# A change to a kernel

A Trainium2 kernel in raw Bass. Each change is traced through the code before it is run; then its result is given, and at the end why.

## The inputs

From the reference program:

~~~python
kernel_name = 'mk_perceiver_d1_seqx_r2_05b1f0'
~~~

The reference program's inputs, by name, type and shape:

~~~text
x: float32 [32, 32, 512]
ctx_1024: float32 [32, 257, 512]
mask_1x1xSxS2_ik0: int32 [1, 1, 32, 257]
L0_xattn_W_q: float32 [512, 512]
L0_xattn_b_q: float32 [512]
L0_xattn_W_k: float32 [512, 512]
L0_xattn_b_k: float32 [512]
L0_xattn_W_v: float32 [512, 512]
L0_xattn_b_v: float32 [512]
L0_xattn_W_o: float32 [512, 512]
L0_xattn_b_o: float32 [512]
L0_attn_Wq: float32 [512, 512]
L0_attn_Wk: float32 [512, 512]
L0_attn_Wv: float32 [512, 512]
L0_attn_Wg: float32 [512, 512]
L0_attn_bg: float32 [512]
L0_attn_Wo: float32 [512, 512]
L0_attn_bo: float32 [512]
L0_attn_ln_gamma: float32 [512]
L0_attn_ln_beta: float32 [512]
L0_ffn_W1: float32 [2048, 512]
L0_ffn_b1: float32 [2048]
L0_ffn_W2: float32 [512, 2048]
L0_ffn_b2: float32 [512]
~~~

## The kernel

This version passes the check below. Parts that the changes do not touch are left out, as marked.

~~~python
from contextlib import ExitStack
import numpy as np
import concourse.bass as bass
from concourse import mybir
ALU = mybir.AluOpType
ACT = mybir.ActivationFunctionType
AX_X = mybir.AxisListType.X
F32 = mybir.dt.float32
F32R = mybir.dt.float32r
BF16 = mybir.dt.bfloat16
I32 = mybir.dt.int32
RADD = bass.bass_isa.ReduceOp.add
P = 128
B, S, D = 32, 32, 512
KEYS = 257
KPAD = KEYS + 1
H, DH = 16, 32
C = D // P
HG = P // DH
T = B * S // P
SPT = P // S
FF = 2048
FC = FF // P
# ... lines 24 to 29 left out
BASE = 16512
def build_block(nc, x, ctx_t, last_t, mask, head_mask, ident, decay,
                w_xq, w_xk, w_xv, w_xo, w_q, w_k, w_v, w_g, w_o, w_1, w_2,
                b_xq, b_xk, b_xv, b_xo, b_g, b_o, gamma, beta, b_1, b_2, last_values, out):
    with ExitStack() as stack:
        def sb(name, shape, dt, offset):
            return nc.alloc_sbuf_tensor_at(name, [P] + shape, dt, offset=BASE + offset)
        def pair(name, shape, offset):
            size = 4 * int(np.prod(shape))
            return [sb(f"{name}_{p}", shape, F32R, offset + size * i) for i, p in enumerate(("high", "low"))]
        def sem(name):
            return stack.enter_context(nc.semaphore(name))
        K = 1024
        X = sb("X", [T, D], F32, 0)
        w1q = sb("w1q", [C, FF], BF16, 16 * K)
        w2q = sb("w2q", [FC, D], BF16, 32 * K)
        idf = sb("idf", [P], F32, 48 * K)
        idb = sb("idb", [P], BF16, 48 * K + 512)
        small_at = 48 * K + 768
        def vec(name, shape):
            nonlocal small_at
            t = sb(name, shape, F32, small_at)
# ... lines 52 to 62 left out
        hmask = vec("hmask", [HG])
        w_sums, w_pairs = vec("w_sums", [2, C]), vec("w_pairs", [2, 2])
# ... lines 65 to 67 left out
        lastT = vec("lastT", [C, B])
        U = 51 * K
        assert small_at <= U
        R = U + 80 * K
        END = 229344 - BASE
        wk, wv = pair("wk", [C, D], U), pair("wv", [C, D], U + 16 * K)
        qT = pair("qT", [C, B * S], U + 32 * K)
        OT = sb("OT", [C, B * S], F32, U + 64 * K)
        row_xo = sb("row_xo", [D], F32, U + 64 * K)
        xT, wxq = pair("xT", [C, B * S], R), pair("wxq", [C, D], R + 32 * K)
        stage = [sb(f"stage{i}", [C, D], F32, R + 48 * K + 8 * K * i) for i in range(2)]
        xn = sb("xn", [2, D], F32, R + 64 * K)
        vlast = sb("vlast", [D], F32, R + 68 * K)
        ctxs = [pair("ctx0", [C, KPAD], R), pair("ctx1", [C, KPAD], R + 8256)]
        kT = pair("kT", [C, KPAD], R + 16512)
        at = R + 24768
# ... lines 84 to 90 stand in the diff
        probs = sb("probs", [C, KEYS], F32, at)
# ... lines 92 to 99 stand in the diff
        dec = sb("dec", [HG, C, P], F32, R + 32 * K)
        row_b1 = sb("row_b1", [FF], F32, R + 40 * K)
        row_gamma, row_beta, row_bg, row_bo, row_b2 = (
            sb(f"row_{n}", [D], F32, R + 64 * K + 2 * K * m) for m, n in enumerate(("gamma", "beta", "bg", "bo", "b2")))
        tn, rT_sb = sb("tn", [D], F32, R), sb("rT_sb", [C, P], F32, R)
        tT = pair("tT", [C, P], R + 2 * K)
        q_sb, k_sb = sb("q_sb", [D], F32, R + 6 * K), sb("k_sb", [D], F32, R + 8 * K)
        tqT, tkT = sb("tqT", [C, P], F32, R + 10 * K), sb("tkT", [C, P], F32, R + 12 * K)
        gT = pair("gT", [C, P], R + 10 * K)
        v_sb, z_sb, th_sb = (sb(n, [D], F32, R + (14 + 2 * m) * K) for m, n in enumerate(("v_sb", "z_sb", "th_sb")))
        s_sb = sb("s_sb", [HG, C, P], F32, R + 20 * K)
        r_sb, y_sb = sb("r_sb", [D], F32, R + 28 * K), sb("y_sb", [D], F32, R + 30 * K)
        h_sb, hq = sb("h_sb", [FF], F32, R + 48 * K), sb("hq", [FF], BF16, R + 56 * K)
        hqT = sb("hqT", [FC, P], BF16, R + 60 * K)
        yq, yqT = sb("yq", [D], BF16, R + 74 * K), sb("yqT", [C, P], BF16, R + 75 * K)
        assert R + 76 * K <= END
        bank = [stack.enter_context(nc.psum_tensor(f"bank{i}", [P, 512], F32)) for i in range(8)]
        bank_b = {i: bank[i][:, :].bitcast(BF16) for i in (0, 5, 6)}
        x_landed, small_landed = sem("x_landed"), sem("small_landed")
        stage_landed = [sem("stage0_landed"), sem("stage1_landed")]
        weights_high, weights_low = sem("weights_high"), sem("weights_low")
        inputs_set, exponents_set, residual_biased = sem("inputs_set"), sem("exponents_set"), sem("residual_biased")
        x_stats, x_moments, x_veps, x_rstd = sem("x_stats"), sem("x_moments"), sem("x_veps"), sem("x_rstd")
        x_scaled, x_turned, xT_high, xT_low = sem("x_scaled"), sem("x_turned"), sem("xT_high"), sem("xT_low")
        last_projected, last_kept, last_stored = sem("last_projected"), sem("last_kept"), sem("last_stored")
        q_projected, q_high, q_low = sem("q_projected"), sem("q_high"), sem("q_low")
        context_landed, context_high, context_split = sem("context_landed"), sem("context_high"), sem("context_split")
        last_landed, heads_spread = [sem("last0_landed"), sem("last1_landed")], sem("heads_spread")
        keys_projected, keys_high, keys_low = sem("keys_projected"), sem("keys_high"), sem("keys_low")
        values_projected, values_kept = sem("values_projected"), sem("values_kept")
# ... lines 130 to 136 stand in the diff
        rows_landed = sem("rows_landed")
        t_stats, t_moments, t_veps, t_rstd = sem("t_stats"), sem("t_moments"), sem("t_veps"), sem("t_rstd")
        t_scaled, t_turned, tT_high, tT_low = sem("t_scaled"), sem("t_turned"), sem("tT_high"), sem("tT_low")
        t_projected, qkv_kept = sem("t_projected"), sem("qkv_kept")
        gates_biased, tanh_ready, gates_ready = sem("gates_biased"), sem("tanh_ready"), sem("gates_ready")
        qk_turned, tqT_kept, tkT_kept = sem("qk_turned"), sem("tqT_kept"), sem("tkT_kept")
        s_ready, s_decayed, retained = sem("s_ready"), sem("s_decayed"), sem("retained")
        rT_kept, r_turned = sem("rT_kept"), sem("r_turned")
        r_stats, r_moments, r_veps, r_rstd = sem("r_stats"), sem("r_moments"), sem("r_veps"), sem("r_rstd")
        r_scaled, r_shifted, r_gated = sem("r_scaled"), sem("r_shifted"), sem("r_gated")
        g_turned, gT_high, gT_low = sem("g_turned"), sem("gT_high"), sem("gT_low")
        r_projected, r_added, t_rebiased = sem("r_projected"), sem("r_added"), sem("t_rebiased")
        y_stats, y_moments, y_veps, y_rstd = sem("y_stats"), sem("y_moments"), sem("y_veps"), sem("y_rstd")
        y_scaled, y_step, y_rounded, y_ready = sem("y_scaled"), sem("y_step"), sem("y_rounded"), sem("y_ready")
        y_turned, yT_kept = sem("y_turned"), sem("yT_kept")
        hidden, h_biased, h_active = sem("hidden"), sem("h_biased"), sem("h_active")
        h_step, h_rounded, h_ready = sem("h_step"), sem("h_rounded"), sem("h_ready")
        h_turned, hT_kept = sem("h_turned"), sem("hT_kept")
        ffn_projected, ffn_biased, out_ready, stored = (
            sem("ffn_projected"), sem("ffn_biased"), sem("out_ready"), sem("stored"))
        block = stack.enter_context(nc.Block())
        def later(n):
            return not isinstance(n, int) or n >= 1
        def hold(dve, place, signal, value):
            dve.wait_ge(signal, value)
            dve.memset(carrier[:, place:place + 1], 0.0)
        def chunked(w):
            return w.rearrange("(c p) n -> p c n", p=P)
        def product(pe, to, left, right):
            for c in range(C):
                for i, j in ((0, 0), (0, 1), (1, 0)):
                    last = pe.matmul(to, left(i, c), right(j, c), start=(c == 0 and i + j == 0),
                                     stop=(c == C - 1 and i == 1))
            return last
        staged_weights = [(w_xq, wxq), (w_xk, wk), (w_xv, wv), (w_xo, wxo)] + [
            (w, wt[n]) for w, n in ((w_q, "q"), (w_k, "k"), (w_v, "v"), (w_g, "g"), (w_o, "o"))]
        small = [(idf[:, :], ident), (bxq[:, :], b_xq), (bxk[:, :], b_xk), (bxv[:, :], b_xv),
                 (hmask[:, :], head_mask), (lastT[:, :, :], last_t.rearrange("c p b -> p c b")),
                 (row_xo[:, :], b_xo.unsqueeze(0).broadcast_to([P, D]))]
        small += [(mask_i[S * j:S * (j + 1), :], mask) for j in range(HG)]
        tail_rows = [(dec[:, :, :, :], decay), (row_b1[:, :], b_1.unsqueeze(0).broadcast_to([P, FF]))]
        tail_rows += [(r[:, :], v.unsqueeze(0).broadcast_to([P, D])) for r, v in (
            (row_gamma, gamma), (row_beta, beta), (row_bg, b_g), (row_bo, b_o), (row_b2, b_2))]
# ... lines 180 to 182 left out
        S_BANK = (5, 6, 3, 1)
        UP_BANK = (5, 6, 3, 4)
        @block.sync
        def _(sp):
            def load_weight(n):
                if n >= 2:
                    sp.wait_ge(weights_low, n - 1)
                    if n == 4:
                        sp.wait_ge(last_projected, 1)
                sp.dma_start(stage[n % 2][:, :, :], chunked(staged_weights[n][0])).then_inc(stage_landed[n % 2], 16)
            sp.dma_start(X[:, :, :], x.rearrange("(t p) d -> p t d", p=P)).then_inc(x_landed, 16)
            load_weight(0)
            load_weight(1)
            load_weight(2)
# ... lines 197 to 220 stand in the diff
                load_weight(n)
            with sp.Fori(0, T) as t:
                sp.wait_ge(out_ready, t + 1)
                sp.dma_start(out[bass.ds(t * P, P), :], X[:, bass.ds(t, 1), :].rearrange("p t d -> p (t d)")).then_inc(stored, 16)
            sp.wait_ge(stored, 16 * T)
        @block.tensor
        def _(pe):
            pe.wait_ge(small_landed, 16 * len(small))
            for t in range(T):
# ... lines 230 to 232 left out
                for c in range(C):
                    last = pe.transpose(bank[t % 2][:, c * P:(c + 1) * P], xn[:, t % 2, c * P:(c + 1) * P], idf[:, :])
                last.then_inc(x_turned, 1)
            staged_ready(pe, 2)
            for c in range(C):
                last = pe.matmul(bank[2][0:B, :], lastT[:, c, :], stage[0][:, c, :], start=(c == 0), stop=(c == C - 1))
            last.then_inc(last_projected, 1)
            pe.wait_ge(weights_low, 1)
            pe.wait_ge(xT_low, T)
            for n in range(2 * C):
                half, g = n // C, n % C
                if n >= C:
                    pe.wait_ge(q_low, n - C + 1)
                product(pe, bank[4 + n % 4][:, :], lambda i, c: wxq[i][:, c, g * P:(g + 1) * P],
                        lambda j, c: xT[j][:, c, half * 512:(half + 1) * 512]).then_inc(q_projected, 1)
            pe.wait_ge(weights_low, 3)
            def project_keys(b, par):
                pe.wait_ge(context_split, b + 1)
                for m in range(C):
                    if m == 0 and later(b):
                        pe.wait_ge(keys_low, 4 * b)
                    if m in (1, 2) and later(b):
# ... lines 255 to 257 left out
                    product(pe, bank[m % 3][:, 0:KPAD], lambda i, c: wk[i][:, c, m * P:(m + 1) * P],
                            lambda j, c: ctxs[par][j][:, c, :]).then_inc(keys_projected, 1)
            def project_values(b, par, half):
                pe.wait_ge(keys_low, 4 * b + 2 + half)
                product(pe, bank[1 + half][:, :], lambda i, c: ctxs[par][i][:, c, half * P:(half + 1) * P],
                        lambda j, c: wv[j][:, c, :]).then_inc(values_projected, 1)
            def score(b, par):
# ... lines 265 to 271 stand in the diff
                                         kT[j][:, g, :], start=(i + j == 0), stop=(i == 1))
                    last.then_inc(scores_ready, 1)
            def turn(b):
                pe.wait_ge(probs_ready, 4 * b + 4)
                for half in range(2):
                    for g in range(C):
# ... lines 278 to 314 stand in the diff
                if t >= 2:
                    pe.wait_ge(o_added, t - 1)
                product(pe, bank[t % 2][:, :], lambda i, c: oT[i][:, c, t * P:(t + 1) * P],
                        lambda j, c: wxo[j][:, c, :]).then_inc(o_projected, 1)
            pe.wait_ge(o_added, T)
            pe.wait_ge(weights_low, len(staged_weights))
            def turn_tokens(t):
                pe.wait_ge(t_scaled, t + 1)
                if later(t):
                    pe.wait_ge(gates_biased, t)
                for c in range(C):
                    last = pe.transpose(bank[2][:, c * P:(c + 1) * P], tn[:, c * P:(c + 1) * P], idf[:, :])
                last.then_inc(t_turned, 1)
            def project_tokens(t, n, ffn=True):
# ... lines 329 to 332 left out
                if n == 1 and later(t):
# ... lines 334 to 336 left out
                if n == 3 and later(t):
# ... lines 338 to 340 left out
            def turn_queries_keys(t):
                for n, source in enumerate((q_sb, k_sb)):
                    pe.wait_ge(qkv_kept, 3 * t + 1 + n)
                    for c in range(C):
                        last = pe.transpose(bank[n][:, c * P:(c + 1) * P], source[:, c * P:(c + 1) * P], idf[:, :])
                    last.then_inc(qk_turned, 1)
            def retention_scores(t):
                pe.wait_ge(tqT_kept, t + 1)
                pe.wait_ge(tkT_kept, t + 1)
                for j in range(HG):
                    if j == 2:
                        pe.wait_ge(qkv_kept, 3 * t + 3)
                    rows = slice(DH * j, DH * (j + 1))
                    for g in range(C):
                        last = pe.matmul(bank[S_BANK[j]][:, g * P:(g + 1) * P], tkT[rows, g, :], tqT[rows, g, :],
                                         start=True, stop=True)
                    last.then_inc(s_ready, 1)
            def retain(t, ffn=True):
                if ffn:
                    pe.wait_ge(ffn_biased, t - 1)
                for j in range(HG):
                    pe.wait_ge(s_decayed, 4 * t + j + 1)
                    for g in range(C):
                        h = HG * g + j
                        last = pe.matmul(bank[7][DH * j:DH * (j + 1), g * P:(g + 1) * P],
                                         v_sb[:, h * DH:(h + 1) * DH], s_sb[:, j, g, :], start=True, stop=True)
                last.then_inc(retained, 1)
            def turn_retained(t):
                pe.wait_ge(rT_kept, t + 1)
                for c in range(C):
                    last = pe.transpose(bank[7][:, c * P:(c + 1) * P], rT_sb[:, c, :], idf[:, :])
                last.then_inc(r_turned, 1)
            def turn_gated(t):
                pe.wait_ge(r_gated, t + 1)
                for c in range(C):
                    last = pe.transpose(bank[2][:, c * P:(c + 1) * P], r_sb[:, c * P:(c + 1) * P], idf[:, :])
                last.then_inc(g_turned, 1)
# ... lines 378 to 383 left out
            def turn_quantised(t):
                pe.wait_ge(y_ready, t + 1)
                for c in range(C):
                    last = pe.transpose(bank_b[0][:, c * P:(c + 1) * P], yq[:, c * P:(c + 1) * P], idb[:, :])
                last.then_inc(y_turned, 1)
            def feed_up(t, quarters):
                pe.wait_ge(yT_kept, t + 1)
                for n in quarters:
                    for c in range(C):
                        last = pe.matmul(bank[UP_BANK[n]][:, :], yqT[:, c, :], w1q[:, c, n * 512:(n + 1) * 512],
                                         start=(c == 0), stop=(c == C - 1))
                    last.then_inc(hidden, 1)
            def turn_hidden(t):
                for half in range(2):
                    pe.wait_ge(h_ready, 2 * t + 1 + half)
                    for c in range(FC // 2):
                        f = half * FC // 2 + c
                        last = pe.transpose(bank_b[5 + half][:, c * P:(c + 1) * P], hq[:, f * P:(f + 1) * P], idb[:, :])
                    last.then_inc(h_turned, 1)
            def feed_down(t):
                for f in range(FC):
                    if f % (FC // 2) == 0:
                        pe.wait_ge(hT_kept, 2 * t + 1 + f // (FC // 2))
                    last = pe.matmul(bank[7][:, :], hqT[:, f, :], w2q[:, f, :], start=(f == 0), stop=(f == FC - 1))
                last.then_inc(ffn_projected, 1)
            def tail(t, front=True, back=True, down=True, more=True):
# ... lines 410 to 428 left out
                if more:
# ... lines 430 to 443 left out
            with pe.Fori(2, T - 1) as t:
                tail(t)
            tail(T - 1, more=False)
            tail(T, front=False, more=False)
            tail(T + 1, front=False, back=False, more=False)
        @block.scalar
        def _(act):
            for dst, src in small:
                act.dma_start(dst, src).then_inc(small_landed, 16)
            def split_weight(n):
                staged_ready(act, n)
                act.activation(staged_weights[n][1][0][:, :, :], stage[n % 2][:, :, :], ACT.Copy).then_inc(weights_high, 1)
            split_weight(0)
            split_weight(1)
            act.wait_ge(small_landed, 16 * len(small))
            for t in range(T):
                act.wait_ge(x_turned, t + 1)
                act.activation(xT[0][:, :, t * P:(t + 1) * P], bank[t % 2][:, :].rearrange("p (c n) -> p c n", c=C),
# ... lines 462 to 468 stand in the diff
                act.activation(qT[0][:, g, half * 512:(half + 1) * 512], bank[4 + n % 4][:, :], ACT.Identity,
                               bias=bxq[:, g:g + 1]).then_inc(q_high, 1)
            def keep_keys(b, m):
                act.wait_ge(keys_projected, 4 * b + m + 1)
                act.activation(kT[0][:, m, :], bank[m % 3][:, 0:KPAD], ACT.Identity,
                               bias=bxk[:, m:m + 1]).then_inc(keys_high, 1)
            def exponentiate(b, g):
                act.wait_ge(scores_masked, 4 * b + g + 1)
                act.activation(probs[:, g, :], probs[:, g, :], ACT.Exp, bias=nmax[:, g:g + 1], scale=-1.0,
                               accum_out=rowsum[:, g:g + 1]).then_inc(exps_ready, 1)
            def keep_values(b, par, half):
# ... lines 480 to 489 stand in the diff
                    exponentiate(b - 1, 1)
                keep_keys(b, 0)
                if later(b):
                    exponentiate(b - 1, 2)
# ... lines 494 to 525 stand in the diff
                if n == 7:
                    act.wait_ge(o_projected, T)
                if n == 8:
                    act.wait_ge(o_low, C)
                split_weight(n)
            def tokens_high(t):
                act.wait_ge(t_turned, t + 1)
                act.activation(tT[0][:, :, :], bank[2][:, :].rearrange("p (c n) -> p c n", c=C), ACT.Copy).then_inc(tT_high, 1)
            def keep_projected(t, n):
                act.wait_ge(t_projected, 4 * t + n + 1)
                act.activation((q_sb, k_sb, v_sb)[n][:, :], bank[QKVG_BANK[n]][:, :], ACT.Copy).then_inc(qkv_kept, 1)
            def keep_queries_keys(t):
                for n, (to, kept) in enumerate(((tqT, tqT_kept), (tkT, tkT_kept))):
                    act.wait_ge(qk_turned, 2 * t + n + 1)
                    act.activation(to[:, :, :], bank[n][:, :].rearrange("p (c n) -> p c n", c=C), ACT.Copy).then_inc(kept, 1)
# ... lines 541 to 545 left out
            def tail(t, front=True, back=True, down=True, more=True):
# ... lines 547 to 551 left out
                if back:
                    act.wait_ge(g_turned, t)
                    act.activation(gT[0][:, :, :], bank[2][:, :].rearrange("p (c n) -> p c n", c=C), ACT.Copy,
# ... lines 555 to 557 left out
                if down:
                    for half in range(2):
                        act.wait_ge(h_turned, 2 * (t - 2) + half + 1)
                        act.activation(hqT[:, half * FC // 2:(half + 1) * FC // 2, :],
                                       bank_b[5 + half][:, :].rearrange("p (c n) -> p c n", n=P), ACT.Copy).then_inc(hT_kept, 1)
# ... lines 563 to 566 left out
                if more:
                    tokens_high(t + 1)
                if back:
                    act.wait_ge(y_turned, t)
                    act.activation(yqT[:, :, :], bank_b[0][:, 0:D].rearrange("p (c n) -> p c n", c=C), ACT.Copy).then_inc(yT_kept, 1)
                if front:
                    act.wait_ge(retained, t + 1)
                    act.activation(rT_sb[:, :, :], bank[7][:, :].rearrange("p (g n) -> p g n", g=C), ACT.Copy).then_inc(rT_kept, 1)
# ... lines 575 to 583 left out
        def _(pool):
# ... lines 585 to 589 left out
            def invert_deviation(norm, eps, n, n_moments, moments, veps, rstd, t):
                _, mom, ve, rs = norm
                pool.wait_ge(moments, n_moments)
                pool.tensor_tensor(ve[:, 0:n], mom[:, 0:n, 1], eps[:, 0:n], ALU.add).then_inc(veps, 1)
# ... lines 594 to 598 left out
            pool.tensor_tensor(X[:, :, :], X[:, :, :], row_xo[:, :].unsqueeze(1).broadcast_to([P, T, D]),
                               ALU.add).then_inc(residual_biased, 1)
            pool.wait_ge(q_low, 2 * C)
            def spread_heads(b, par):
                if later(b - 1):
                    pool.wait_ge(scores_ready, 4 * (b - 1))
                for i in range(2):
                    source = qT[i][:, :, bass.ds(b * S, S)].bitcast(F32).unsqueeze(2).broadcast_to([P, C, HG, S])
                    pool.tensor_tensor(qbd[par][i][:, :, :, :], source,
                                       hmask[:, :].unsqueeze(1).unsqueeze(3).broadcast_to([P, C, HG, S]),
                                       ALU.mult).then_inc(heads_spread, 1)
# ... lines 610 to 613 left out
            def load_chunk(n):
                to = stage[n % 2][:, :, :] if chunks[n].ndim == 3 else flat[n % 2]
                pool.dma_start(to, chunks[n]).then_inc(ffn_landed[n % 2], 16)
            def chunk_ready(n):
                pool.wait_ge(ffn_landed[n % 2], 16 * (n // 2 + 1))
            def pass_chunk(n):
                pool.wait_ge(ffn_summed, n + 1)
# ... lines 621 to 631 left out
            def quantise_chunk(n):
                m = n - 8
                chunk_ready(n)
                at = flat[n % 2]
                to = w1q[:, m, :] if m < C else w2q[:, 4 * (m - C):4 * (m - C + 1), :].rearrange("p f d -> p (f d)")
                pool.tensor_scalar(at, at, w_inv[:, m // C:m // C + 1], ROUND, ALU.mult, ALU.add).then_inc(ffn_step, 1)
                pool.wait_ge(ffn_step, 3 * m + 1)
                pool.tensor_scalar(at, at, ROUND, 1.0, ALU.subtract, ALU.min).then_inc(ffn_step, 1)
                pool.wait_ge(ffn_step, 3 * m + 2)
                last = pool.tensor_scalar(to, at, -1.0, None, ALU.max).then_inc(ffn_step, 1)
# ... lines 642 to 665 left out
            def add_bias(t):
                pool.wait_ge(t_scaled, t + 1)
                at = X[:, bass.ds(t, 1), :].rearrange("p t d -> p (t d)")
                pool.tensor_tensor(at, at, row_bo[:, :], ALU.add).then_inc(t_rebiased, 1)
# ... lines 670 to 686 left out
        def _(dve):
# ... lines 688 to 692 left out
            dve.memset(raw[:, :, KEYS:KPAD], 0.0).then_inc(inputs_set, 1)
            dve.wait_ge(small_landed, 16 * len(small))
            dve.tensor_scalar(mbias_early[:, :], mask_i[:, :], 0, MASKED, ALU.is_equal, ALU.mult).then_inc(inputs_set, 1)
            dve.tensor_copy(idb[:, :], idf[:, :]).then_inc(inputs_set, 1)
# ... lines 697 to 705 left out
            def turned_low(t):
                dve.wait_ge(xT_high, t + 1)
                part = (slice(None), slice(None), slice(t * P, (t + 1) * P))
                dve.tensor_tensor(xT[1][part], bank[t % 2][:, :].rearrange("p (c n) -> p c n", c=C),
                                  xT[0][part].bitcast(F32), ALU.subtract).then_inc(xT_low, 1)
            for t in range(T):
                if t >= 2:
                    dve.wait_ge(x_turned, t - 1)
                dve.tensor_scalar(xn[:, t % 2, :], X[:, t, :], x_norm[1][:, t, 0:1], x_norm[3][:, t:t + 1],
                                  ALU.subtract, ALU.mult).then_inc(x_scaled, 1)
# ... lines 716 to 720 left out
            for n in range(2 * C):
                half, g = n // C, n % C
                dve.wait_ge(q_high, n + 1)
                part = (slice(None), g, slice(half * 512, (half + 1) * 512))
                dve.scalar_tensor_tensor(out=qT[1][part], in0=bank[4 + n % 4][:, :], scalar=bxq[:, g:g + 1],
                                         in1=qT[0][part].bitcast(F32), op0=ALU.add, op1=ALU.subtract).then_inc(q_low, 1)
# ... lines 727 to 729 left out
            def split_context(b, par):
                dve.wait_ge(context_landed, 16 * b + 16)
                if later(b - 1):
                    dve.wait_ge(values_projected, 2 * (b - 1))
                high, low = ctxs[par]
                dve.tensor_copy(high[:, :, :], raw[:, :, :]).then_inc(context_high, 1)
                dve.wait_ge(context_high, b + 1)
# ... lines 737 to 742 stand in the diff
                                         accum_out=nmax[:, g:g + 1]).then_inc(scores_masked, 1)
            def keep_keys_low(b, m):
                dve.wait_ge(keys_high, 4 * b + m + 1)
                dve.scalar_tensor_tensor(out=kT[1][:, m, :], in0=bank[m % 3][:, 0:KPAD], scalar=bxk[:, m:m + 1],
                                         in1=kT[0][:, m, :].bitcast(F32), op0=ALU.add, op1=ALU.subtract).then_inc(keys_low, 1)
            def invert_sums(b, pair_):
                dve.wait_ge(exps_ready, 4 * b + 2 * pair_ + 2)
                part = slice(2 * pair_, 2 * pair_ + 2)
                dve.reciprocal(rrow[:, part], rowsum[:, part]).then_inc(sums_inverted, 1)
# ... lines 752 to 764 stand in the diff
                normalise(b, 1)
# ... lines 766 to 772 stand in the diff
                keep_keys_low(b, 0)
                keep_keys_low(b, 1)
                if later(b):
                    invert_sums(b - 1, 0)
                    normalise(b - 1, 0)
                    normalise(b - 1, 1)
                keep_keys_low(b, 2)
                if later(b):
                    invert_sums(b - 1, 1)
                    normalise(b - 1, 2)
                    normalise(b - 1, 3)
                keep_keys_low(b, 3)
# ... lines 785 to 801 stand in the diff
                dve.scalar_tensor_tensor(out=oT[1][:, g, :], in0=OT[:, g, :], scalar=bxv[:, g:g + 1],
                                         in1=oT[0][:, g, :].bitcast(F32), op0=ALU.add, op1=ALU.subtract).then_inc(o_low, 1)
            split_weight(4)
            for t in range(T):
                dve.wait_ge(o_projected, t + 1)
                dve.tensor_tensor(X[:, t, :], X[:, t, :], bank[t % 2][:, :], ALU.add).then_inc(o_added, 1)
                if t in (2, 4):
# ... lines 809 to 813 left out
            def tile(t):
                return X[:, bass.ds(t, 1), :].rearrange("p t d -> p (t d)")
            def moments_of(source, norm, stats, moments, n, place):
                dve.bn_stats(norm[0][:, 0, :], source).then_inc(stats, 1)
                hold(dve, place, stats, n)
                dve.bn_aggr(norm[1][:, 0, :], norm[0][:, 0, :]).then_inc(moments, 1)
            def normalise_tokens(t):
                moments_of(tile(t), t_norm, t_stats, t_moments, t + 1, 4)
                dve.wait_ge(t_rstd, t + 1)
                dve.tensor_scalar(tn[:, :], tile(t), t_norm[1][:, 0, 0:1], t_norm[3][:, 0:1],
                                  ALU.subtract, ALU.mult).then_inc(t_scaled, 1)
# ... lines 825 to 828 left out
            def quantiser(scales, step, n, weight):
                dve.wait_ge(step, 4 * n + 1)
                dve.tensor_scalar(scales[:, 1:2], scales[:, 0:1], QUANT_EPS, 1.0 / QB, ALU.max, ALU.mult).then_inc(step, 1)
                dve.wait_ge(step, 4 * n + 2)
                dve.reciprocal(scales[:, 2:3], scales[:, 1:2]).then_inc(step, 1)
                dve.tensor_scalar(scales[:, 3:4], scales[:, 1:2], w_scale[:, weight:weight + 1], None, ALU.mult).then_inc(step, 1)
                dve.wait_ge(step, 4 * n + 4)
            def quantise_tokens(t, between=None):
# ... lines 837 to 840 left out
                dve.tensor_scalar(y_sb[:, :], tile(t), y_norm[1][:, 0, 0:1], y_norm[3][:, 0:1],
                                  ALU.subtract, ALU.mult).then_inc(y_scaled, 1)
# ... lines 843 to 845 left out
                dve.tensor_scalar(y_sb[:, :], y_sb[:, :], y_quant[:, 2:3], ROUND, ALU.mult, ALU.add).then_inc(y_rounded, 1)
                dve.wait_ge(y_rounded, t + 1)
                dve.tensor_scalar(yq[:, :], y_sb[:, :], ROUND, QB, ALU.subtract, ALU.min).then_inc(y_ready, 1)
            def bias_hidden(t, n):
                part = slice(n * 512, (n + 1) * 512)
                dve.wait_ge(hidden, 4 * t + n + 1)
                dve.scalar_tensor_tensor(out=h_sb[:, part], in0=bank[UP_BANK[n]][:, :], scalar=y_quant[:, 3:4],
                                         in1=row_b1[:, part], op0=ALU.mult, op1=ALU.add).then_inc(h_biased, 1)
            def gate(t):
                dve.wait_ge(t_projected, 4 * t + 4)
                dve.tensor_tensor(z_sb[:, :], bank[QKVG_BANK[3]][:, :], row_bg[:, :], ALU.add).then_inc(gates_biased, 1)
            def finish_gate(t):
                dve.wait_ge(tanh_ready, t + 1)
                dve.scalar_tensor_tensor(out=z_sb[:, :], in0=th_sb[:, :], scalar=1.0, in1=z_sb[:, :],
                                         op0=ALU.add, op1=ALU.mult).then_inc(gates_ready, 1)
            def decay_scores(t):
                for j in range(HG):
                    dve.wait_ge(s_ready, 4 * t + j + 1)
                    dve.tensor_tensor(s_sb[:, j, :, :], bank[S_BANK[j]][:, :].rearrange("p (c n) -> p c n", c=C),
                                      dec[:, j, :, :], ALU.mult).then_inc(s_decayed, 1)
# ... lines 866 to 869 left out
            def quantise_hidden(t, half):
                part = slice(half * FF // 2, (half + 1) * FF // 2)
                dve.tensor_scalar(h_sb[:, part], h_sb[:, part], h_quant[:, 2:3], ROUND, ALU.mult, ALU.add).then_inc(h_rounded, 1)
                dve.wait_ge(h_rounded, 2 * t + half + 1)
                dve.tensor_scalar(hq[:, part], h_sb[:, part], ROUND, QB, ALU.subtract, ALU.min).then_inc(h_ready, 1)
            def scale_retained(t):
# ... lines 876 to 878 left out
                dve.scalar_tensor_tensor(out=r_sb[:, :], in0=bank[7][:, :], scalar=r_norm[1][:, 0, 0:1],
                                         in1=row_gamma[:, :], op0=ALU.subtract, op1=ALU.mult).then_inc(r_scaled, 1)
            def gate_retained(t):
                dve.wait_ge(r_rstd, t + 1)
                dve.wait_ge(r_scaled, t + 1)
                dve.scalar_tensor_tensor(out=r_sb[:, :], in0=r_sb[:, :], scalar=r_norm[3][:, 0:1],
                                         in1=row_beta[:, :], op0=ALU.mult, op1=ALU.add).then_inc(r_shifted, 1)
                dve.wait_ge(r_shifted, t + 1)
                dve.wait_ge(gates_ready, t + 1)
                dve.tensor_tensor(r_sb[:, :], r_sb[:, :], z_sb[:, :], ALU.mult).then_inc(r_gated, 1)
            def add_forward(t):
                part = h_sb[:, 0:D]
                dve.wait_ge(ffn_projected, t + 1)
                dve.scalar_tensor_tensor(out=part, in0=bank[7][:, :], scalar=h_quant[:, 3:4],
                                         in1=row_b2[:, :], op0=ALU.mult, op1=ALU.add).then_inc(ffn_biased, 1)
                dve.wait_ge(ffn_biased, t + 1)
                dve.tensor_tensor(tile(t), tile(t), part, ALU.add).then_inc(out_ready, 1)
# ... lines 896 to 901 left out
            def add_retained(t):
                dve.wait_ge(r_projected, t + 1)
                dve.wait_ge(t_rebiased, t + 1)
                dve.tensor_tensor(tile(t), tile(t), bank[4][:, :], ALU.add).then_inc(r_added, 1)
                hold(dve, 7, r_added, t + 1)
            def tail(t, front=True, back=True, down=True, more=True):
# ... lines 908 to 922 left out
                if more:
# ... lines 924 to 934 left out
                if more:
# ... lines 936 to 940 left out
            with dve.Fori(2, T - 1) as t:
                tail(t)
            tail(T - 1, more=False)
            tail(T, front=False, more=False)
            tail(T + 1, front=False, back=False, more=False)
def shape_constants():
    ident = np.eye(P, dtype=np.float32)
    head_mask = np.repeat(np.eye(HG, dtype=np.float32), DH, axis=0)
    gammas = 1.0 - 2.0 ** (-5.0 - np.arange(H, dtype=np.float64))
    s, t = np.meshgrid(np.arange(P), np.arange(P), indexing="ij")
    seen = (s // S == t // S) & (t >= s)
    decay = np.where(seen[None], gammas[:, None, None] ** np.maximum(t - s, 0)[None], 0.0) / np.sqrt(float(DH))
    decay = decay.reshape(C, HG, P, P).transpose(2, 1, 0, 3)
    return ident, head_mask, np.ascontiguousarray(decay.astype(np.float32))
def layout(inputs):
# ... lines 956 to 970 stand in the diff
    return {n: np.ascontiguousarray(a) for n, a in arrays.items()}
def kernel(**inputs):
    import concourse.bacc as bacc
    from concourse.bass_utils import run_bass_kernel_spmd
    arrays = layout(inputs)
# ... lines 976 to 982 stand in the diff
    return r.results[0]["out"].reshape(B, S, D)
~~~

## The check

Each version is built for the chip and then run in the instruction-level simulator with its race detector on. The run must end, and the outputs must be finite and agree with the reference within bounds. A version can fail by a data race, a semaphore race, a deadlock, NaN or inf, wrong values, a read of memory that it has not written, or a refusal by the build. The simulator fills memory that was never written with NaN and refuses most reads of bytes that still belong to an earlier tile.

## Change 1, to the kernel above

~~~diff
--- before.py
+++ after.py
@@ -84,7 +84,7 @@
         vals = sb("vals", [2, 2, D], F32, at)
         qbd = [pair("qbd0", [C, HG, S], at + 8 * K), pair("qbd1", [C, HG, S], at + 12 * K)]
         pT = sb("pT", [2, C, P], F32, at + 16 * K)
-        pT_last = sb("pT_last", [C, P], F32, at + 20 * K)
+        last_part, o_sb = sb("last_part", [C, DH], F32, at + 20 * K), sb("o_sb", [C, DH], F32, at + 20 * K + 512)
         mbias = sb("mbias", [KEYS], F32, at + 22 * K)
         assert at + 22 * K + 4 * KEYS <= R + 48 * K
         at = R + 64 * K
@@ -92,8 +92,8 @@
         mask_i = sb("mask_i", [KEYS], I32, at + 6208 + 4128)
         mbias_early = sb("mbias_early", [KEYS], F32, at + 6208 + 4128 + 1056)
         raw = sb("raw", [C, KPAD], F32, at + 6208)
-        v_last = [sb("v_last0", [D], F32, at + 4160), sb("v_last1", [D], F32, at + 6208 + 4128)]
-        assert at + 6208 + 4128 + 2 * K <= END
+        v_last = [sb(f"v_last{i}", [C, DH], F32, at + 4160 + 512 * i) for i in range(2)]
+        assert at + 6208 + 4128 + 1056 + 4 * KEYS <= END
         wxo = pair("wxo", [C, D], U + 48 * K)
         oT = pair("oT", [C, B * S], R)
         wt = {n: pair("w" + n, [C, D], U + 16 * K * m) for m, n in enumerate("qkvgo")}
@@ -130,7 +130,8 @@
         scores_ready, scores_masked, exps_ready = sem("scores_ready"), sem("scores_masked"), sem("exps_ready")
         sums_inverted, probs_ready = sem("sums_inverted"), sem("probs_ready")
         probs_turned, probs_kept = sem("probs_turned"), sem("probs_kept")
-        mixed, mixed_kept = sem("mixed"), sem("mixed_kept")
+        last_weighed, mixed, mixed_kept = sem("last_weighed"), sem("mixed"), sem("mixed_kept")
+        mixed_turned, OT_kept = sem("mixed_turned"), sem("OT_kept")
         ffn_landed = [sem("ffn0_landed"), sem("ffn1_landed")]
         ffn_summed, ffn_step, ffn_scaled = sem("ffn_summed"), sem("ffn_step"), sem("ffn_scaled")
         o_high, o_low, o_projected, o_added = sem("o_high"), sem("o_low"), sem("o_projected"), sem("o_added")
@@ -197,24 +198,28 @@
             sp.wait_ge(inputs_set, 2)
             sp.dma_start(raw[:, :, 0:KEYS], ctx_t[:, :, 0, :].rearrange("c p k -> p c k")).then_inc(context_landed, 16)
             sp.wait_ge(last_kept, 1)
-            sp.dma_start(last_values, vlast[0:B, :]).then_inc(last_stored, 16)
+            sp.dma_start(last_values, vlast[0:B, :].rearrange("b (j w) -> b j w", j=HG)).then_inc(last_stored, 16)
             sp.wait_ge(last_stored, 16)
-            sp.dma_start(v_last[0][0:1, :], last_values[0:1, :]).then_inc(last_landed[0], 16)
+            def load_last(b, par):
+                sp.dma_start(v_last[par][:, :, :],
+                             last_values[bass.ds(b, 1), :, :].rearrange("b j w -> (b j) w").unsqueeze(1).broadcast_to(
+                                 [HG, S, C * DH])).then_inc(last_landed[par], 16)
+            load_last(0, 0)
             def load(b, par):
                 sp.wait_ge(context_split, b)
                 sp.dma_start(raw[:, :, 0:KEYS],
                              ctx_t[:, :, bass.ds(b, 1), :].rearrange("c p b k -> p c (b k)")).then_inc(context_landed, 16)
                 if later(b - 1):
-                    sp.wait_ge(mixed, b - 1)
-                sp.dma_start(v_last[par][0:1, :], last_values[bass.ds(b, 1), :]).then_inc(last_landed[par], 16)
+                    sp.wait_ge(last_weighed, b - 1)
+                load_last(b, par)
             load(1, 1)
-            with sp.Fori(0, B // 2 - 1) as i:
-                load(2 * i + 2, 0)
-                load(2 * i + 3, 1)
+            with sp.Fori(1, B // 2) as i:
+                load(2 * i, 0)
+                load(2 * i + 1, 1)
             sp.wait_ge(ffn_step, 24)
             for n in range(3, 5):
                 load_weight(n)
-            sp.wait_ge(mixed, B)
+            sp.wait_ge(OT_kept, B)
             for dst, src in tail_rows:
                 sp.dma_start(dst, src).then_inc(rows_landed, 16)
             for n in range(5, len(staged_weights)):
@@ -265,7 +270,7 @@
                 pe.wait_ge(heads_spread, 2 * b + 2)
                 pe.wait_ge(keys_low, 4 * b + 4)
                 if later(b):
-                    pe.wait_ge(probs_kept, 3 * b)
+                    pe.wait_ge(probs_kept, 2 * b)
                 for g in range(C):
                     for i, j in ((0, 0), (0, 1), (1, 0)):
                         last = pe.matmul(bank[4 + g][:, 0:KPAD], qbd[par][i][:, g, :, :].rearrange("p j q -> p (j q)"),
@@ -278,37 +283,42 @@
                         last = pe.transpose(bank[4 + half][:, g * P:(g + 1) * P],
                                             probs[:, g, half * P:(half + 1) * P], idf[:, :])
                     last.then_inc(probs_turned, 1)
-                for g in range(C):
-                    last = pe.transpose(bank[6][0:1, g * P:(g + 1) * P], probs[:, g, KEYS - 1:KEYS], idf[:, :])
-                last.then_inc(probs_turned, 1)
-            def mix(b, par, nth):
-                pe.wait_ge(probs_kept, 3 * b + 3)
+            def mix(b, par):
+                pe.wait_ge(probs_kept, 2 * b + 2)
                 pe.wait_ge(values_kept, 2 * b + 2)
-                pe.wait_ge(last_landed[par], 16 * nth + 16)
                 if later(b):
                     pe.wait_ge(mixed_kept, b)
                 for g in range(C):
-                    to, own = bank[3][:, g * P:(g + 1) * P], slice(g * P, (g + 1) * P)
                     for half in range(2):
-                        pe.matmul(to, vals[:, par, half, own], pT[:, half, g, :], start=(half == 0), stop=False)
-                    last = pe.matmul(to, v_last[par][0:1, own], pT_last[0:1, g, :], start=False, stop=True)
+                        for j in range(HG):
+                            h = HG * g + j
+                            last = pe.matmul(bank[3][DH * j:DH * (j + 1), g * DH:(g + 1) * DH],
+                                             pT[:, half, g, j * S:(j + 1) * S], vals[:, par, half, h * DH:(h + 1) * DH],
+                                             start=(half == 0), stop=(half == 1))
                 last.then_inc(mixed, 1)
-            def sequence(b, par, nth):
+            def turn_mixed(b):
+                pe.wait_ge(mixed_kept, b + 1)
+                pe.transpose(bank[3][:, P:2 * P], o_sb[:, :, :].rearrange("p g w -> p (g w)"), idf[:, :]).then_inc(mixed_turned, 1)
+            def sequence(b, par):
                 project_keys(b, par)
+                if later(b - 1):
+                    turn_mixed(b - 2)
                 project_values(b, par, 0)
                 if later(b):
                     turn(b - 1)
                 project_values(b, par, 1)
                 if later(b):
-                    mix(b - 1, 1 - par, nth)
+                    mix(b - 1, 1 - par)
                 score(b, par)
-            sequence(0, 0, 0)
-            with pe.Fori(0, B // 2 - 1) as i:
-                sequence(2 * i + 1, 1, i)
-                sequence(2 * i + 2, 0, i)
-            sequence(B - 1, 1, B // 2 - 1)
+            sequence(0, 0)
+            sequence(1, 1)
+            with pe.Fori(1, B // 2) as i:
+                sequence(2 * i, 0)
+                sequence(2 * i + 1, 1)
+            turn_mixed(B - 2)
             turn(B - 1)
-            mix(B - 1, 1, B // 2 - 1)
+            mix(B - 1, 1)
+            turn_mixed(B - 1)
             pe.wait_ge(weights_low, 4)
             pe.wait_ge(o_low, C)
             for t in range(T):
@@ -462,7 +472,8 @@
                                ACT.Copy).then_inc(xT_high, 1)
             split_weight(2)
             act.wait_ge(last_projected, 1)
-            act.activation(vlast[0:B, :], bank[2][0:B, :], ACT.Copy).then_inc(last_kept, 1)
+            act.activation(vlast[0:B, :].rearrange("b (j g w) -> b g j w", j=HG, g=C),
+                           bank[2][0:B, :].rearrange("b (g j w) -> b g j w", g=C, j=HG), ACT.Copy).then_inc(last_kept, 1)
             for n in range(2 * C):
                 half, g = n // C, n % C
                 act.wait_ge(q_projected, n + 1)
@@ -480,10 +491,13 @@
                 act.wait_ge(values_projected, 2 * b + half + 1)
                 act.activation(vals[:, par, half, :], bank[1 + half][:, :], ACT.Copy).then_inc(values_kept, 1)
             def keep_turned(b):
-                for n, to in enumerate((pT[:, 0, :, :], pT[:, 1, :, :], pT_last[0:1, :, :])):
-                    act.wait_ge(probs_turned, 3 * b + n + 1)
-                    rows = 1 if n == 2 else P
-                    act.activation(to, bank[4 + n][0:rows, :].rearrange("p (g n) -> p g n", g=C), ACT.Copy).then_inc(probs_kept, 1)
+                for half in range(2):
+                    act.wait_ge(probs_turned, 2 * b + half + 1)
+                    act.activation(pT[:, half, :, :], bank[4 + half][:, :].rearrange("p (g n) -> p g n", g=C), ACT.Copy).then_inc(probs_kept, 1)
+            def keep_output(b):
+                act.wait_ge(mixed_turned, b + 1)
+                act.activation(OT[:, :, bass.ds(b * S, S)], bank[3][:, P:2 * P].rearrange("p (j q) -> p j q", j=HG),
+                               ACT.Copy).then_inc(OT_kept, 1)
             def sequence(b, par):
                 if later(b):
                     exponentiate(b - 1, 0)
@@ -494,32 +508,36 @@
                     exponentiate(b - 1, 3)
                 for m in range(1, C):
                     keep_keys(b, m)
+                if later(b - 1):
+                    keep_output(b - 2)
                 keep_values(b, par, 0)
                 if later(b):
                     keep_turned(b - 1)
                 keep_values(b, par, 1)
-            def sum_magnitudes(i, k):
-                act.wait_ge(ffn_landed[k], 16 * i + 16)
+            def sum_magnitudes(n, k):
+                act.wait_ge(ffn_landed[k], 8 * (n - k) + 16)
                 flat = stage[k][:, :, :].rearrange("p c n -> p (c n)")
                 act.activation(flat, flat, ACT.Abs,
-                               accum_out=w_sums[:, :, :].rearrange("p m c -> p (m c)")[:, bass.ds(2 * i + k, 1)]).then_inc(ffn_summed, 1)
+                               accum_out=w_sums[:, :, :].rearrange("p m c -> p (m c)")[:, bass.ds(n, 1)]).then_inc(ffn_summed, 1)
             sequence(0, 0)
-            with act.Fori(0, C) as i:
-                sum_magnitudes(i, 0)
+            sequence(1, 1)
+            with act.Fori(1, C + 1) as i:
+                sum_magnitudes(2 * i - 2, 0)
+                sequence(2 * i, 0)
+                sum_magnitudes(2 * i - 1, 1)
                 sequence(2 * i + 1, 1)
-                sum_magnitudes(i, 1)
-                sequence(2 * i + 2, 0)
-            with act.Fori(C, B // 2 - 1) as i:
+            with act.Fori(C + 1, B // 2) as i:
+                sequence(2 * i, 0)
                 sequence(2 * i + 1, 1)
-                sequence(2 * i + 2, 0)
-            sequence(B - 1, 1)
+            keep_output(B - 2)
             for g in range(C):
                 exponentiate(B - 1, g)
             act.wait_ge(q_low, 2 * C)
             act.wait_ge(heads_spread, 2 * B)
             split_weight(3)
             keep_turned(B - 1)
-            act.wait_ge(mixed_kept, B)
+            keep_output(B - 1)
+            act.wait_ge(OT_kept, B)
             for g in range(C):
                 act.activation(oT[0][:, g, :], OT[:, g, :], ACT.Identity, bias=bxv[:, g:g + 1]).then_inc(o_high, 1)
             for n in range(4, len(staged_weights)):
@@ -737,6 +755,8 @@
                 dve.tensor_tensor(low[:, :, :], raw[:, :, :], high[:, :, :].bitcast(F32),
                                   ALU.subtract).then_inc(context_split, 1)
             def mask_scores(b, g):
+                if g == 0 and later(b):
+                    hold(dve, 5, last_weighed, b)
                 hold(dve, g, scores_ready, 4 * b + g + 1)
                 dve.tensor_tensor_reduce(out=probs[:, g, :], in0=bank[4 + g][:, 0:KEYS], in1=mbias[:, :], scale=-SCALE,
                                          scalar=BIG, op0=ALU.add, op1=ALU.min,
@@ -752,13 +772,18 @@
             def normalise(b, g):
                 dve.wait_ge(sums_inverted, 2 * b + g // 2 + 1)
                 dve.tensor_scalar(probs[:, g, :], probs[:, g, :], rrow[:, g:g + 1], None, ALU.mult).then_inc(probs_ready, 1)
+            def weigh_last(b, par, nth):
+                dve.wait_ge(last_landed[par], 16 * nth + 16)
+                if later(b):
+                    dve.wait_ge(mixed_kept, b)
+                hold(dve, 6, probs_ready, 4 * b + 4)
+                dve.tensor_tensor(last_part[:, :, :], v_last[par][:, :, :],
+                                  probs[:, :, KEYS - 1:KEYS].broadcast_to([P, C, DH]), ALU.mult).then_inc(last_weighed, 1)
             def keep_mixed(b):
+                dve.wait_ge(last_weighed, b + 1)
                 dve.wait_ge(mixed, b + 1)
-                for j in range(HG):
-                    rows = slice(DH * j, DH * (j + 1))
-                    own = bank[3][rows, :].rearrange("p (g j q) -> p g j q", g=C, j=HG)[:, :, j, :]
-                    last = dve.tensor_copy(OT[rows, :, bass.ds(b * S, S)], own)
-                last.then_inc(mixed_kept, 1)
+                dve.tensor_tensor(o_sb[:, :, :], last_part[:, :, :], bank[3][:, 0:P].rearrange("p (g w) -> p g w", g=C),
+                                  ALU.add).then_inc(mixed_kept, 1)
             def softmax(b):
                 invert_sums(b, 0)
                 normalise(b, 0)
@@ -766,7 +791,7 @@
                 invert_sums(b, 1)
                 normalise(b, 2)
                 normalise(b, 3)
-            def sequence(b, par, more=True):
+            def sequence(b, par, nth, more=True):
                 if later(b):
                     for g in range(C):
                         mask_scores(b - 1, g)
@@ -785,17 +810,21 @@
                 if more:
                     split_context(b + 1, 1 - par)
                 if later(b):
+                    weigh_last(b - 1, 1 - par, nth + par - 1)
                     keep_mixed(b - 1)
             split_context(0, 0)
-            sequence(0, 0)
-            with dve.Fori(0, B // 2 - 1) as i:
-                sequence(2 * i + 1, 1)
-                sequence(2 * i + 2, 0)
-            sequence(B - 1, 1, more=False)
+            sequence(0, 0, 0)
+            sequence(1, 1, 0)
+            with dve.Fori(1, B // 2 - 1) as i:
+                sequence(2 * i, 0, i)
+                sequence(2 * i + 1, 1, i)
+            sequence(B - 2, 0, B // 2 - 1)
+            sequence(B - 1, 1, B // 2 - 1, more=False)
             for g in range(C):
                 mask_scores(B - 1, g)
             softmax(B - 1)
             split_weight(3)
+            weigh_last(B - 1, 1, B // 2 - 1)
             keep_mixed(B - 1)
             for g in range(C):
                 dve.wait_ge(o_high, g + 1)
@@ -956,15 +985,17 @@
     f = {n: np.asarray(a) for n, a in inputs.items()}
     ident, head_mask, decay = shape_constants()
     ctx = f["ctx_1024"]
+    def by_place(a):
+        return a.reshape(C, HG, DH, -1).transpose(1, 0, 2, 3).reshape(D, -1)
     turned = ctx.transpose(2, 0, 1).reshape(C, P, B, KEYS)
     arrays = {
         "x": f["x"].reshape(B * S, D), "ctx_t": turned, "last_t": turned[:, :, :, KEYS - 1],
         "mask": f["mask_1x1xSxS2_ik0"].reshape(S, KEYS), "head_mask": head_mask, "ident": ident, "decay": decay,
-        "w_xq": f["L0_xattn_W_q"], "w_xk": f["L0_xattn_W_k"], "w_xv": f["L0_xattn_W_v"], "w_xo": f["L0_xattn_W_o"],
+        "w_xq": f["L0_xattn_W_q"], "w_xk": f["L0_xattn_W_k"], "w_xv": f["L0_xattn_W_v"], "w_xo": by_place(f["L0_xattn_W_o"]),
         "w_q": f["L0_attn_Wq"], "w_k": f["L0_attn_Wk"], "w_v": f["L0_attn_Wv"], "w_g": f["L0_attn_Wg"],
         "w_o": f["L0_attn_Wo"], "w_1": f["L0_ffn_W1"].T, "w_2": f["L0_ffn_W2"].T,
         "b_xq": f["L0_xattn_b_q"].reshape(C, P).T, "b_xk": f["L0_xattn_b_k"].reshape(C, P).T,
-        "b_xv": f["L0_xattn_b_v"].reshape(C, P).T, "b_xo": f["L0_xattn_b_o"], "b_g": f["L0_attn_bg"],
+        "b_xv": by_place(f["L0_xattn_b_v"]).reshape(C, P).T, "b_xo": f["L0_xattn_b_o"], "b_g": f["L0_attn_bg"],
         "b_o": f["L0_attn_bo"], "gamma": f["L0_attn_ln_gamma"], "beta": f["L0_attn_ln_beta"],
         "b_1": f["L0_ffn_b1"], "b_2": f["L0_ffn_b2"],
     }
@@ -976,7 +1007,7 @@
     nc = bacc.Bacc("TRN2", target_bir_lowering=False, num_devices=1)
     args = {n: nc.dram_tensor(f"in_{n}", a.shape, mybir.dt.from_np(a.dtype), kind="ExternalInput").ap()
             for n, a in arrays.items()}
-    last_values = nc.dram_tensor("last_values", (B, D), F32, kind="Internal").ap()
+    last_values = nc.dram_tensor("last_values", (B, HG, C * DH), F32, kind="Internal").ap()
     out = nc.dram_tensor("out", (B * S, D), F32, kind="ExternalOutput").ap()
     build_block(nc, last_values=last_values, out=out, **args)
     r = run_bass_kernel_spmd(nc, [{f"in_{n}": a for n, a in arrays.items()}], core_ids=[0])
~~~

### Trace

1. Hunks in order.
- Layout: `pT_last` gives way to `last_part` and `o_sb`; `v_last` becomes two [C, DH] tiles.
- Semaphores: `last_weighed`, `mixed_turned` and `OT_kept` are new.
- SP: `last_values` is stored as [B, HG, 128]; `load_last` replicates it over 128 partitions; loops start at 1; the tail rows wait on `OT_kept`.
- PE: `turn` makes 2 increments instead of 3; `mix` writes bank 3 columns 0:128 with queries on partitions; `turn_mixed` writes columns 128:256.
- ACT: `vlast` is permuted; `keep_turned` is shortened; `keep_output` writes `OT`; the `sum_magnitudes` calls move.
- DVE: an extra hold in `mask_scores`, a new `weigh_last`, a rewritten `keep_mixed`, and `nth` arguments.
- Host: `by_place` on `w_xo` and `b_xv`; `last_values` is reshaped.

2. Space. With `at` = R+24768, `pT` ends at at+20K, `last_part` takes 512 bytes, `o_sb` the next 512, and `mbias` starts at at+22K. In the second region (R+64K), `probs` takes 4112 bytes, `v_last` spans 4160 to 5184, and `raw` starts at 6208. The assert: R = 134144, plus 65536+6208+4128+1056+1028 gives 212100, below END = 212832.

3. `v_last` lies inside the old `vlast` (4096 to 6144). Can the first load overwrite `vlast` while it is being stored? `sp.wait_ge(last_stored, 16)` precedes `load_last(0, 0)`. `probs` touches 16 bytes of `vlast`. DVE reaches `mask_scores(0)` only after `split_context(1)`, whose context DMA is issued after that same wait, so this is ordered too.

4. Operand of `load_last`: the source is [4, 32, 128] with step 0 in the middle and the destination is [128, 4, 32]. Both hold 16384 elements in the same flat order: partition 32j+q receives row j. A source may repeat, says the Trainium skill on DMA. The shapes differ by dimension; whether the builder insists on equal shapes is not shown, so this remains a small risk.

5. `last_landed` counts. `sequence(2i, 0, i)` calls `weigh_last(2i-1, 1, i-1)`; the loads of parity 1 are b = 1, 3, ..., so b = 2i-1 has index i-1. `sequence(2i+1, 1, i)` gives (2i, 0, i). The first is (0, 0, 0) and the last is (31, 1, 15), waiting for 256. SP loads 0, 1, then 2 to 31. `load(b)` waits `last_weighed` b-1, which is `weigh_last(b-2)`, the last reader of that parity. At most one load per semaphore is in flight.

6. Does SP's wait create a cycle? DVE in sequence(b) needs raw b+1, issued after `load_last(b)`, which needs `weigh_last(b-2)`, at the end of DVE's sequence(b-1). No cycle forms.

7. Counts of `probs_turned` and `probs_kept`: 2 per b. `keep_turned` waits 2b+1 and 2b+2; `mix(b)` waits 2b+2; `score(b)` waits 2b, meaning `keep_turned(b-1)` is done with banks 4 and 5. Banks 6 and 7 were read by DVE before `probs_ready` 4b, awaited by `turn(b-1)`, which is ahead of `score(b)`.

8. `mix` accumulation. For each g the order is half 0 over j, then half 1 over j. In quadrant j the g=0 group ends before g=1 starts, and the four open groups are in four different quadrants. The Trainium skill (PSUM) states that a first matmul clears bits only in bank × written quadrants and leaves data, so finished columns stay. lhsT is [128, 32], rhs [128, 32], output partitions 32j: legal column tiles, like those of `retain`.

9. Bank 3 now has PE, DVE and ACT on it. Could `mix(b-1)` write while ACT runs `keep_output(b-2)`? `mix(b-1)` waits `probs_kept` 2b, incremented by `keep_turned(b-1)`, which ACT issues after `keep_output(b-2)`; the skill calls ScalarE strict FIFO. `turn_mixed(b-2)` waits `mixed_kept` b-1, so DVE has finished reading `mix(b-2)`. `keep_output(b-3)` precedes `mix(b-2)`, hence also this transpose. DVE's `keep_mixed(b-1)` waits `mixed` b, after `keep_output(b-2)` by the same chain. At the end, `mix(31)` needs `probs_kept` 64, behind `keep_output(30)`. No overlap remains.

10. `o_sb` reuse: `keep_mixed(b)` waits `mixed` b+1. PE issues `mix(b)` in sequence(b+1) after `turn_mixed(b-1)`, the previous reader, and matmuls complete in program order. For b=31, `turn_mixed(30)` precedes `mix(31)`.

11. DVE reads after its own writes. `weigh_last` holds on `probs_ready` 4b+4 before reading `probs`; `keep_mixed` waits `last_weighed` b+1. `last_part` is rewritten after `mixed_kept` b. `mask_scores(b, 0)` holds on `last_weighed` b before overwriting `probs`. Hold columns 5 and 6 sit below column 7, already in use. One operand of `keep_mixed` is PSUM, the permitted number; the broadcast `probs` column is [P, 4, 1] to [P, 4, 32].

12. Deadlock around the delayed output: ACT's `keep_output(b-2)` waits PE's `turn_mixed(b-2)`, after `project_keys(b)`, whose evacuations by ACT (`keep_keys`) come earlier. That transpose waits `keep_mixed(b-2)`, at the end of DVE's sequence(b-1), fed by `mix(b-2)` of PE's sequence(b-1). Each edge goes back one sequence. For b = 2 it starts with `turn_mixed(0)`; `later(0)` skips b = 1. The calls after the loops add 30 and 31 on PE and ACT, so `OT_kept` reaches 32.

13. `sum_magnitudes`: n runs 0 to 7 over i = 1..4; the wait is 8·(n−k)+16, giving 16, 16, 32, 32, up to 64. Sum n now follows ACT's sequence(n+1), one later than before, which needs `spread_heads(n)` through `exponentiate(n)`. Would Pool block on `pass_chunk(n)` before that spread? Pool's interleaving is left out and cannot be decided.

14. `OT`: written by ACT, read by ACT after `OT_kept` 32 and by DVE after `o_high`. It overlaps `row_xo`, read by Pool before `spread_heads(0)`; the first `OT` write follows scores of b=0. `oT` covers `vals` and `kT`, last read before `turn_mixed(31)`. `row_b1` covers `last_part` and `o_sb`, and the row tiles cover `probs` and `v_last`; those DMAs wait `OT_kept` 32, after every such read.

15. Values. `o_sb` partition 32j+q, column 32g+w; transposed to partition 32g+w, column 32j+q; `keep_output` places it in `OT[32g+w, j, 32b+q]`. `by_place` orders rows (j, g, w), matching chunk j, for `w_xo` and `b_xv`. `vlast` goes from (g j w) to (j g w), so `v_last[32j+q, g, w]` is head 4g+j, and `mix` uses `h = HG * g + j`. Keys 0 to 255 come from `vals`, key 256 from `last_part`. Consistent.

16. Weighing: no fault follows from the printed lines. The riskiest new access is ACT's read of bank 3 beside PE's next `mix`, closed by `pe.wait_ge(probs_kept, 2 * b + 2)`. Residual doubts are Pool's hidden order and the unequal DMA shapes. The forecast is a pass.

Verdict before the run: it passes the check (chance of passing: 80 in 100).

### Result

The version passed the check.

## Why change 1 passed

A near version failed with a data race:

~~~text
RaceCondition: Single-core race (core 0)
READ(wxq_low_102) without proper synchronization with prior op WRITE(v_last0_121) that updates last0_landed to 16, but this READ only waited on last0_landed >= 0. The prior op is SDMA packets on HWDGE queue of SP (qSPDynamicHW) engines 0,1,2,3 (#6 on engine 0).
Prior Instruction I-183 :  SP DMACopy wait:S[last_stored]>=16 out=[dt.float32@v_last0_121_set:[[128, 128], [1, 1], [1, 128]]] in=[dt.float32@last_values_set:[[128, 4], [0, 32], [1, 128]]] queue=qSPDynamicHW mode=Copy oob_is_err=True cce_op=AluOpType.bypass single_packet=False ant_dge_precooked=False  update:S[last0_landed]+=16
[cut]
~~~

From that version to this one:

~~~diff
--- before.py
+++ after.py
@@ -86,5 +86,4 @@
         pT = sb("pT", [2, C, P], F32, at + 16 * K)
         last_part, o_sb = sb("last_part", [C, DH], F32, at + 20 * K), sb("o_sb", [C, DH], F32, at + 20 * K + 512)
-        v_last = [sb(f"v_last{i}", [C, DH], F32, at + 21 * K + 512 * i) for i in range(2)]
         mbias = sb("mbias", [KEYS], F32, at + 22 * K)
         assert at + 22 * K + 4 * KEYS <= R + 48 * K
@@ -94,4 +93,5 @@
         mbias_early = sb("mbias_early", [KEYS], F32, at + 6208 + 4128 + 1056)
         raw = sb("raw", [C, KPAD], F32, at + 6208)
+        v_last = [sb(f"v_last{i}", [C, DH], F32, at + 4160 + 512 * i) for i in range(2)]
         assert at + 6208 + 4128 + 1056 + 4 * KEYS <= END
         wxo = pair("wxo", [C, D], U + 48 * K)
@@ -299,6 +299,4 @@
             def turn_mixed(b):
                 pe.wait_ge(mixed_kept, b + 1)
-                if b > 0 if isinstance(b, int) else False:
-                    pe.wait_ge(OT_kept, b)
                 pe.transpose(bank[3][:, P:2 * P], o_sb[:, :, :].rearrange("p g w -> p (g w)"), idf[:, :]).then_inc(mixed_turned, 1)
             def sequence(b, par):
~~~

The riskiest choice is where `v_last` lies, because SP fills it early. `load_last(0, 0)` waits only on `last_stored`, behind `last_kept` and `last_projected`. PE signals `last_projected` before its query projections begin, so nothing in that chain says `wxq` is finished with.

The passing lines put the tiles at R+64K+4160 to R+64K+5184, inside `vlast` (R+64K+4096 to R+64K+6144). The last reader of `vlast` is the store to `last_values`, and `sp.wait_ge(last_stored, 16)` is exactly its completion.

The near version used `at + 21 * K` with `at` = R+24768, so `v_last0` covered R+46272 to R+46784. `wxq` low covers R+40960 to R+49152. The message names I-183, the DMA write of `v_last0` after `wait:S[last_stored]>=16`, and a READ of `wxq_low` that waited on `last0_landed >= 0`. The reading instruction is cut from the message; it is likely a PE matmul of `product` with `wxq[i]`.

The kernel before the change also kept `v_last0` at offset 4160, behind the same wait. `last_part` and `o_sb` do lie over `wxq` low, but DVE writes them after its `q_high` loop, which follows every projection.

The rule comes from the code's offsets and the message: reused bytes that another engine has read need a wait or a barrier covering their last reader before a DMA overwrites them.

On a chip. No chip run of this version is shown, and a pass in the simulator leaves that open.

The trace in hindsight. The forecast was right. Step 3 decided it: it found `v_last` inside `vlast` and closed the overlap with `last_stored`. The trace never compared `last_part` and `o_sb` with `wxq` low beneath them; DVE's `q_high` waits close that. Recounted: in step 12, "Each edge goes back one sequence" is false: only the wait of `turn_mixed(b-2)` on `keep_mixed(b-2)` does, while the other two edges join engines within the same sequence; the step's conclusion of no deadlock stands. Step 4 left the builder's view of unequal DMA shapes open; the pass settles that the build accepts them, and the near message shows the step-0 source pattern. Step 13 rested on left-out Pool lines; the pass shows no deadlock in the simulator.

To carry over. When a DMA-filled tile is moved onto reused SBUF, work out its byte range, list every earlier tensor there, and check that a wait which the DMA's engine passes before issuing it covers the last reader of each one.
